# A change to a kernel

A Trainium2 kernel in Tile for eight cores. Each change is traced through the code before it is run; then its result is given, and at the end why.

## The inputs

From the reference program:

~~~python
kernel_name = 'mk_seq_postln_d1_jaxref_r8_ef3ef9'
_drawn_inputs = setup_float32
def setup_float32(seed: int=0):
    np.random.seed(seed)
    _w = jnp.asarray
    def _L0_attn_setup():
        import jax, jax.numpy as jnp
        import numpy as np
        HIDDEN = 512
        NHQ = 32
        NHKV = 8
        HEAD_DIM = HIDDEN // NHQ
        THETA = 10000.0
        def _rope(x, theta_base):
            b, h, s, d = x.shape
            inv_freq = 1.0 / theta_base ** (jnp.arange(0, d, 2, dtype=jnp.float32)[:d // 2] / d)
            freqs = jnp.arange(s, dtype=jnp.float32)[:, None] * inv_freq[None, :]
            cos = jnp.cos(freqs).astype(x.dtype)
            sin = jnp.sin(freqs).astype(x.dtype)
            x1, x2 = (x[..., :d // 2], x[..., d // 2:])
            return jnp.concatenate([x1 * cos - x2 * sin, x2 * cos + x1 * sin], axis=-1)
        key = jax.random.key(0)
        ks = jax.random.split(key, 5)
        std = 1.0 / np.sqrt(HIDDEN)
        x = jax.random.normal(ks[0], (2, 256, HIDDEN), dtype=jnp.float32)
        Wq = jax.random.normal(ks[1], (HIDDEN, HIDDEN), dtype=jnp.float32) * std
        Wk = jax.random.normal(ks[2], (HIDDEN, NHKV * HEAD_DIM), dtype=jnp.float32) * std
        Wv = jax.random.normal(ks[3], (HIDDEN, NHKV * HEAD_DIM), dtype=jnp.float32) * std
        Wo = jax.random.normal(ks[4], (HIDDEN, HIDDEN), dtype=jnp.float32) * std
        return {'x': x, 'Wq': Wq, 'Wk': Wk, 'Wv': Wv, 'Wo': Wo}
    _L0_attn_in = _L0_attn_setup()
    def _L0_ffn_setup():
        import jax, jax.numpy as jnp
        import numpy as np
        TOP_K = 2
        key = jax.random.key(0)
        k0, k1, k2 = jax.random.split(key, 3)
        B, S, D, H, E = (4, 256, 512, 512, 8)
        sc = 1.0 / np.sqrt(D).astype(np.float32)
        x = jax.random.normal(k0, (B, S, D), dtype=jnp.float32)
        W_gate = jax.random.normal(k1, (D, E), dtype=jnp.float32) * sc
        b_gate = jnp.zeros((E,), dtype=jnp.float32)
        W_e = jax.random.normal(k2, (E, D, H), dtype=jnp.float32) * sc
        b_e = jnp.zeros((E, H), dtype=jnp.float32)
        return {'x': x, 'W_gate': W_gate, 'b_gate': b_gate, 'W_e': W_e, 'b_e': b_e}
    _L0_ffn_in = _L0_ffn_setup()
    _d = {'L0_attn_x': _L0_attn_in['x'], 'L0_attn_Wq': _L0_attn_in['Wq'], 'L0_attn_Wk': _L0_attn_in['Wk'], 'L0_attn_Wv': _L0_attn_in['Wv'], 'L0_attn_Wo': _L0_attn_in['Wo'], 'L0_ffn_W_gate': _L0_ffn_in['W_gate'], 'L0_ffn_b_gate': _L0_ffn_in['b_gate'], 'L0_ffn_W_e': _L0_ffn_in['W_e'], 'L0_ffn_b_e': _L0_ffn_in['b_e']}
    _x0 = _d['L0_attn_x']
    _d['L0_attn_x'] = jax.random.normal(jax.random.fold_in(jax.random.key(0), 1), (2, 1024, 512), dtype=_x0.dtype)
    del _x0
    return _d
def setup_float32(seed=0):
    import zlib
    import numpy as np
    out = dict(_drawn_inputs(seed))
    spreads = {'L0_ffn_b_gate': (0.0, 0.1), 'L0_ffn_b_e': (0.0, 0.1)}
    factors = {}
    for name, (base, spread) in spreads.items():
        noise = np.random.default_rng([zlib.crc32(name.encode()), seed]).standard_normal(out[name].shape)
        drawn = base * np.exp(spread * noise) if base else spread * noise
        out[name] = jnp.asarray(drawn.astype(out[name].dtype))
    for name, factor in factors.items():
        out[name] = (out[name] * factor).astype(out[name].dtype)
    return out
def setup_inputs():
    return {k: jnp.asarray(v).astype(jnp.bfloat16) for k, v in setup_float32(0).items()}
~~~

## The kernel

This version passes the check below.

~~~python
from contextlib import ExitStack
import ml_dtypes
import numpy as np
import concourse.bass as bass
from concourse import mybir
from concourse.libnrt import PhysicalAddress, get_dma_mask_from_physical, logical_to_physical_core_id
BF = mybir.dt.bfloat16
F32 = mybir.dt.float32
F16 = mybir.dt.float16
ALU = mybir.AluOpType
ACTF = mybir.ActivationFunctionType
ENG = mybir.EngineType
AX = mybir.AxisListType
S, D, NH, NKV, HD, E = 1024, 512, 32, 8, 16, 8
P = 128
def input_shard_spec():
    return {"L0_attn_x": ("core_a", None, None)}
def _tables():
    inv = 1.0 / 10000.0 ** (np.arange(0, HD, 2, dtype=np.float32) / HD)
    fr = np.arange(S, dtype=np.float32)[:, None] * inv[None, :]
    cos, sin = np.cos(fr), np.sin(fr)
    cosf = np.concatenate([cos, cos], 1)
    sinf = np.concatenate([-sin, sin], 1)
    c = np.arange(256)
    kt = np.zeros((5, P, 256), np.float32)
    for i in range(5):
        tok = 4 * c + i if i < 4 else 4 * (32 * (c // 128) + c % 32) + c % 128 // 32
        for j in range(4):
            kt[i, 32 * j:32 * j + 16] = cosf[tok].T
            kt[i, 32 * j + 16:32 * j + 32] = sinf[tok].T
    qt = np.zeros((4, P, 2, 32), np.float32)
    for i in range(4):
        t = 4 * (128 * np.arange(2)[None, :] + np.arange(128)[:, None]) + i
        qt[i, :, :, :16] = cosf[t]
        qt[i, :, :, 16:] = sinf[t]
    m, j, r, g = np.ogrid[:64, :2, :4, :32]
    tm = np.stack([np.where(4 * (32 * j + g) + r <= 4 * m + i, 0.0, -1e30).reshape(64, 256) for i in range(4)])
    mk = np.zeros((4, P, 32), np.float32)
    for i in range(4):
        for r in range(4):
            for g in range(32):
                mk[i, 32 * r + g] = (4 * g + r <= 4 * np.arange(32) + i)
    return kt, qt.reshape(4, P, 64), mk, tm
def kernel(tc, ins, outs):
    nc = tc.nc
    x, out = ins["L0_attn_x"], outs[0]
    Wq, Wk, Wv, Wo = (ins["L0_attn_" + n] for n in ("Wq", "Wk", "Wv", "Wo"))
    Wg, bg, We, be = (ins["L0_ffn_" + n] for n in ("W_gate", "b_gate", "W_e", "b_e"))
    kt_np, qt_np, mk_np, tm_np = _tables()
    bfnp = ml_dtypes.bfloat16
    tab_d = nc.inline_tensor(np.concatenate([
        kt_np[:4].astype(np.float16).view(np.uint16), np.broadcast_to(kt_np[4:].astype(np.float16).view(np.uint16), (4, P, 256)),
        mk_np.astype(bfnp).view(np.uint16), qt_np.astype(np.float32).view(np.uint16)], 2), name="tables")
    tmask_d = nc.inline_tensor(tm_np.astype(bfnp), name="tmaskd")
    pid = nc.partition_id()
    ii = pid & 3
    b4 = pid & 4
    with ExitStack() as st:
        cst = st.enter_context(tc.sbuf_pool(name="cst", bufs=1))
        wk2 = st.enter_context(tc.sbuf_pool(name="wk2", bufs=2))
        ppool = st.enter_context(tc.sbuf_pool(name="pp", bufs=6))
        rpool = st.enter_context(tc.sbuf_pool(name="rp", bufs=6))
        psO = st.enter_context(tc.psum_pool(name="psO", bufs=1))
        psM = st.enter_context(tc.psum_pool(name="psM", bufs=3))
        st_ps = st.enter_context(ExitStack())
        pz = {"z": None, "s": st_ps.enter_context(tc.psum_pool(name="psS", bufs=2))}
        idf = cst.tile([P, P + 64], BF, name="ident_sb")
        ident = idf[:, 0:P]
        fold = idf[:, P:P + 64]
        x_sb = cst.tile([64, 4, D], BF, name="x_sb")
        Wk_sb = cst.tile([P, 4, 128], BF, name="Wk_sb")
        Wv_sb = cst.tile([P, 4, 128], BF, name="Wv_sb")
        Wq_sb = cst.tile([P, 4, D], BF, name="Wq_sb")
        tab = cst.tile([P, 672], mybir.dt.uint16, name="tab_sb")
        ktab = tab[:, 0:512].bitcast(F16).rearrange("p (t n) -> p t n", t=2)
        mask = tab[:, 512:544].bitcast(BF)
        qtab = tab[:, 544:672].bitcast(F32).rearrange("p (t n) -> p t n", t=2)
        xo = cst.tile([P, 2, D], BF, name="xo")
        ones = cst.tile([P, P], BF, name="ones")
        Wo_sb = cst.tile([P, 4, D], BF, name="Wo_sb")
        Wg_sb = cst.tile([P, 4, E], BF, name="Wg_sb")
        We_sb = cst.tile([P, E, 4, D], BF, name="We_sb")
        bgb = cst.tile([P, E], BF, name="bgb")
        bE = cst.tile([P, D], BF, name="bE")
        wTs = [cst.tile([P, 64], BF, name=f"wT{i}") for i in range(2)]
        avg = cst.tile([P, P], F32, name="avg")
        nb2 = cst.tile([P, 4, D], BF, name="nb2")
        warm = cst.tile([P, 512], BF, name="warm")
        scr = cst.tile([P, 1], F32, name="scr")
        mhalf = cst.tile([P, 1], F32, name="mhalf")
        half = cst.tile([P, 1], F32, name="half")
        epsc = cst.tile([P, 1], F32, name="epsc")
        nc.vector.memset(warm[:], 0.0)
        nc.vector.memset(mhalf[:], -0.5)
        xon = x.rearrange("o (t p r) d -> t p (o r) d", t=2, p=P, r=4)
        Wqv = Wq.rearrange("(p k) n -> p k n", p=P)
        def load(eng, *which):
            for w in which:
                eng.dma_start(out=dmas[w][0], in_=dmas[w][1])
        dmas = dict(
            x=(x_sb[:].rearrange("p r d -> p (r d)"), x.rearrange("o (p r) d -> p (o r) d", r=4)[0:64]),
            Wk=(Wk_sb[:], Wk.rearrange("(p k) n -> p k n", p=P)),
            xo0=(xo[:, 0:1], xon[0][:, bass.ds(ii, 1), :]), xo1=(xo[:, 1:2], xon[1][:, bass.ds(ii, 1), :]),
            Wq0=(Wq_sb[:, :, 0:256], Wqv[:, :, 0:256]), Wq1=(Wq_sb[:, :, 256:512], Wqv[:, :, 256:512]),
            tab=(tab[:], tab_d[bass.ds(ii, 1), :, :].rearrange("o p n -> (o p) n")),
            Wv=(Wv_sb[:], Wv.rearrange("(p k) n -> p k n", p=P)), Wo=(Wo_sb[:], Wo.rearrange("(k p) n -> p k n", p=P)),
            Wg=(Wg_sb[:], Wg.rearrange("(p k) n -> p k n", p=P)), be=(bE[0:E], be[:, :]),
            bg=(bgb[:], bg.rearrange("(o e) -> o e", o=1).to_broadcast([P, E])))
        for h in range(2):
            dmas[f"nb{h}"] = (nb2[64 * h:64 * h + 64], be.rearrange("(q h) n -> h q n", h=2)[h:h + 1].to_broadcast([64, 4, D]))
        for e in range(E):
            dmas[f"We{e}"] = (We_sb[:, e], We[e].rearrange("(p k) n -> p k n", p=P))
        def warmup(n, wps=None):
            if wps is None:
                wps = psM.tile([P, 512], F32, name="wps", tag="m")[:]
            for i in range(n):
                nc.tensor.matmul(wps, lhsT=warm[:, 0:P], rhs=warm[:, 0:wps.free_size()], start=True, stop=True)
        Vaug = cst.tile([P, 8, 8, 32], BF, name="Vaug")
        WkE = cst.tile([P, 4, 8, 2, HD], BF, name="WkE")
        xT = cst.tile([P, 4, 2, P], BF, name="xT")
        xq = [cst.tile([P, 4, P], BF, name=f"xq{t}") for t in range(2)]
        KT0 = cst.tile([P, 2, 2, P], BF, name="KT0")
        kvm = [cst.tile([P, 3, 64 + 64 * i], BF, name=f"kvm{i}") for i in range(2)]
        kve = [cst.tile([P, 8, 3, 64 + 64 * i], BF, name=f"kve{i}") for i in range(2)]
        sel = [cst.tile([P, 3, 2 + 2 * i, P], BF, name=f"sel{i}") for i in range(2)]
        QT = [cst.tile([P, 2, 4, P], BF, name=f"QT{t}") for t in range(2)]
        WoC = cst.tile([P, 4, D], BF, name="WoC")
        mxd = cst.tile([P, 4, 64], BF, name="mxd")
        O_tok = [cst.tile([P, D], BF, name=f"O_tok{s}") for s in range(4)]
        wmean = cst.tile([P, 4], F32, name="wmean")
        pinv = cst.tile([P, 1], BF, name="pinv")
        ninv = cst.tile([P, 1], BF, name="ninv")
        xhl = cst.tile([P, 4], F32, name="xhl")
        wtree = cst.tile([P, 2, 512], F32, name="wtree")
        junk = cst.tile([P, D], BF, name="junk")
        land = [cst.tile([64, 8, 2 if i == 0 else 1, D], BF, name=f"land{i}") for i in range(3)]
        groups = [list(range(8))]
        mine = cst.tile([1, 1], F32, name="mine")
        every = cst.tile([1, 8, 1], F32, name="every")
        good = cst.tile([1, 1], mybir.dt.int32, name="good")
        rcpA = cst.tile([64, 8, 16], F32, name="rcpA")
        nmask = cst.tile([P, 32], F32, name="nmask")
        tmask = cst.tile([64, 256], BF, name="tmask")
        shared = [l[:] for l in land]
        st_cc = st.enter_context(ExitStack())
        cc = st_cc.enter_context(tc.collective(replica_groups=groups, shared_outs=shared + [every[:]] + [k[:] for k in kve], sems=6))
        def key_rows(j, hf, hs):
            if j < 2:
                return KT0[hs, hf, j]
            return sel[0][hs, hf, j - 2] if j < 4 else sel[1][hs, hf, j - 4]
        def x_tr(r, act):
            ps = psM.tile([P, 4, 2, 64], BF, name="xps", tag="m")
            for k in range(4):
                for u in range(2):
                    nc.tensor.transpose(ps[:, k, u], x_sb[:, r + u, k::4], ident[0:64, 0:64])
            o = xT[:].rearrange("p k b (r g) -> p k r b g", r=4)
            eng = nc.scalar.copy if act else nc.vector.tensor_copy
            for u in range(2):
                eng(out=o[:, :, r + u], in_=ps[:, :, u].rearrange("p k (b g) -> p k b g", b=2))
        def xq_tr(t, act):
            ps = psM.tile([P, 4, P], BF, name="xqps", tag="m")
            for k in range(4):
                nc.tensor.transpose(ps[:, k], xo[:, t, k::4], ident)
            (nc.scalar.copy if act else nc.vector.tensor_copy)(out=xq[t][:], in_=ps[:])
        qps, qds = {}, {}
        def q_proj(t, f):
            qps[t, f] = psM.tile([P, 256], F32, name="qp", tag="m")
            for k in range(4):
                nc.tensor.matmul(qps[t, f][:], lhsT=xq[t][:, k], rhs=Wq_sb[:, k, 256 * f:256 * f + 256], start=k == 0, stop=k == 3)
        def q_rope(t, f, between=None):
            qa = wk2.tile([P, 16, HD], F32, name="qa")
            qb = wk2.tile([P, 16, HD], F32, name="qb")
            qd = qds[t, f] = wk2.tile([P, 4, 4, 2, HD], BF, name="qd")
            qpv = qps[t, f][:].rearrange("p (h d) -> p h d", h=16)
            cosb = qtab[:, t, 0:16].unsqueeze(1).to_broadcast([P, 16, HD])
            s0 = qtab[:, t, 16:24].unsqueeze(1).to_broadcast([P, 16, 8])
            s1 = qtab[:, t, 24:32].unsqueeze(1).to_broadcast([P, 16, 8])
            nc.vector.tensor_tensor(out=qa[:], in0=qpv, in1=cosb, op=ALU.mult)
            nc.vector.tensor_tensor(out=qb[:, :, 0:8], in0=qpv[:, :, 8:16], in1=s0, op=ALU.mult)
            nc.vector.tensor_tensor(out=qb[:, :, 8:16], in0=qpv[:, :, 0:8], in1=s1, op=ALU.mult)
            if between:
                between()
            nc.vector.tensor_tensor(out=qd[:, :, :, 0, :].rearrange("p q j d -> p j q d"),
                                    in0=qa[:].rearrange("p (j q) d -> p j q d", j=4),
                                    in1=qb[:].rearrange("p (j q) d -> p j q d", j=4), op=ALU.add)
            qdf = qd[:].rearrange("p q j c d -> p (q j) c d")
            nc.vector.tensor_copy(out=qdf[:, :, 1, :], in_=qdf[:, :, 0, :])
        def q_tr(t, f, act):
            qtp = psM.tile([P, 4, P], BF, name="qtp", tag="m")
            qdv = qds[t, f][:].rearrange("p q j c d -> p q (j c d)")
            for q in range(4):
                nc.tensor.transpose(qtp[:, q], qdv[:, q], ident)
            (nc.scalar.copy if act else nc.vector.tensor_copy)(out=QT[t][:, f], in_=qtp[:])
        kps = {}
        def k_proj(hf):
            kp = kps[hf] = psM.tile([P, 256], F32, name="kp", tag="m")
            for k in range(4):
                nc.tensor.matmul(kp[:], lhsT=WkE[:, k, 4 * hf:4 * hf + 4].rearrange("p g c d -> p (g c d)"),
                                 rhs=xT[:, k].rearrange("p b q -> p (b q)"), start=k == 0, stop=k == 3)
        def k_fin(hf):
            nc.vector.tensor_tensor(out=KT0[:, hf].rearrange("p b q -> p (b q)"), in0=kps[hf][:], in1=ktab[:, 1], op=ALU.mult)
        def v_proj(act):
            vp = psM.tile([P, 2, 128], F32, name="vp", tag="m")
            for jb in range(2):
                for k in range(4):
                    nc.tensor.matmul(vp[:, jb], lhsT=xT[:, k, jb], rhs=Wv_sb[:, k], start=k == 0, stop=k == 3)
            (nc.scalar.copy if act else nc.vector.tensor_copy)(out=Vaug[:, 0:2, :, 0:16].rearrange("p j g d -> p (j g) d"),
                                                               in_=vp[:].rearrange("p j (g d) -> p (j g) d", g=8))
        def kv_own(t):
            n = 64 + 64 * t
            kp = psM.tile([P, 3, n], F32, name="kvp", tag="m")
            for c in range(3):
                for k in range(4):
                    w = WkE[:, k, 4 * c:4 * c + 4].rearrange("p g c d -> p (g c d)") if c < 2 else Wv_sb[:, k]
                    nc.tensor.matmul(kp[:, c], lhsT=w, rhs=xq[t][:, k, P - n:P], start=k == 0, stop=k == 3)
            tab = ktab[:, 0, 64 + 64 * t:128 + 128 * t].unsqueeze(1).to_broadcast([P, 2, n])
            nc.vector.tensor_tensor(out=kvm[t][:, 0:2], in0=kp[:, 0:2], in1=tab, op=ALU.mult)
            nc.vector.tensor_copy(out=kvm[t][:, 2], in_=kp[:, 2])
            cc.remote_dma_broadcast_einops(kve[t][:], kvm[t][:], remote_sem=cc.sems[4 + t], repeat="R p c f -> S p R c f")
        def kv_take(t):
            cc.wait_inc(cc.sems[4 + t], 16, acquire=[kve[t][:]])
            src = kve[t][:, bass.ds(b4, 4)].rearrange("p r c (b g) -> p (c b) r g", g=32)
            nc.vector.tensor_copy(out=sel[t][:].rearrange("p c b (r g) -> p (c b) r g", r=4), in_=src)
        def v_tr(t, act):
            n = 2 + 2 * t
            ps = psM.tile([P, n, P], BF, name="vtp", tag="m")
            for b in range(n):
                nc.tensor.transpose(ps[:, b], sel[t][:, 2, b], ident)
            (nc.scalar.copy if act else nc.vector.tensor_copy)(out=Vaug[:, n:2 * n, :, 0:16].rearrange("p j g d -> p (j g) d"),
                                                               in_=ps[:].rearrange("p j (g d) -> p (j g) d", g=8))
        def wo_mean_act(k):
            nc.scalar.activation(out=junk[:], in_=Wo_sb[:, k], func=ACTF.Copy, scale=-1.0 / D, accum_out=wmean[:, k:k + 1])
        wsrc = [Wo_sb[:, 2:4]]
        def wo_mean(part):
            for i in range(1) if part == 0 else range(1, 9):
                n = 256 >> i
                nxt = wtree[:, :, 512 - 2 * n:512 - n]
                nc.gpsimd.tensor_tensor(out=nxt, in0=wsrc[0][:, :, 0:n], in1=wsrc[0][:, :, n:2 * n], op=ALU.add)
                wsrc[0] = nxt
            if part:
                nc.gpsimd.tensor_scalar(out=wmean[:, 2:4], in0=wsrc[0].rearrange("p k o -> p (k o)"), scalar1=-1.0 / D, scalar2=0.0, op0=ALU.mult, op1=ALU.add)
        def wo_center(k):
            for c in (k, k + 1):
                nc.gpsimd.tensor_scalar(out=WoC[:, c], in0=Wo_sb[:, c], scalar1=wmean[:, c:c + 1], scalar2=1.0, op0=ALU.add, op1=ALU.mult)
        def x_mean():
            mp = psM.tile([P, 4], F32, name="mp", tag="m")
            for s in range(4):
                for h in range(2):
                    for k in range(4):
                        nc.tensor.matmul(mp[64 * h:64 * h + 64, s:s + 1], lhsT=xq[s // 2][:, k, 64 * (s % 2):64 * (s % 2) + 64], rhs=ninv[:],
                                         start=k == 0, stop=k == 3)
            hi = wk2.tile([P, 4], BF, name="xhi")
            nc.vector.tensor_copy(out=hi[:], in_=mp[:])
            nc.vector.tensor_copy(out=xhl[0:64], in_=hi[0:64])
            nc.vector.tensor_tensor(out=xhl[64:128], in0=mp[64:128], in1=hi[64:128], op=ALU.subtract)
            nc.gpsimd.tensor_tensor(out=mxd[:], in0=fold.unsqueeze(1).to_broadcast([P, 4, 64]),
                                    in1=xhl[:].unsqueeze(2).to_broadcast([P, 4, 64]), op=ALU.mult)
        pts, OTt = {}, {}
        def diag_mask(eng, pt):
            pm = pt[:, :, :, 0:128].rearrange("p u q (b n) -> p (u q) b n", b=2)[:, :, :, 0:32]
            eng.tensor_tensor(out=pm, in0=pm, in1=mask.unsqueeze(1).unsqueeze(1).to_broadcast([P, 8, 2, 32]), op=ALU.mult)
        def scores(g, on_dve=False):
            s, hf, pr = g
            t, h = divmod(s, 2)
            q0 = 64 * h
            dgl = pr == s
            nB = 32 if dgl else 64
            w = 64 + nB
            sps = []
            for jp in range(2):
                sp = pz["s"].tile([P, 2, 512], F32, name="sp", tag="s")
                spv = sp[:, :, 0:4 * w].rearrange("p u (q n) -> p u q n", q=4)
                sps.append(spv)
                for b in range(2):
                    j = 2 * pr + b
                    o0, n = (0, 64) if b == 0 else (64, nB)
                    for u in range(2):
                        jj = 2 * jp + u
                        nc.tensor.matmul(spv[:, u, :, o0:o0 + n], lhsT=key_rows(j, hf, slice(32 * jj, 32 * jj + 32)),
                                         rhs=QT[t][32 * jj:32 * jj + 32, hf, :, q0 + 64 - n:q0 + 64], start=True, stop=True)
            pts[g] = []
            for jp in range(2):
                pt = ppool.tile([P, 2, 4, 128], BF, name="pt")
                nc.scalar.activation(out=pt[:, :, :, 0:w], in_=sps[jp], func=ACTF.Exp, scale=0.25)
                if dgl and not on_dve and jp == 0:
                    diag_mask(nc.gpsimd, pt)
                pts[g].append(pt)
        def pv(g):
            s, hf, pr = g
            nB = 32 if pr == s else 64
            if hf == 0 and pr == 0:
                OTt[s] = psO.tile([P, 2, 4, 64], F32, name="OTs")
            OT = OTt[s][:, hf]
            for b in range(2):
                j = 2 * pr + b
                o0, n = (0, 64) if b == 0 else (64, nB)
                for jj in range(4):
                    nc.tensor.matmul(OT[32 * jj:32 * jj + 32, :, 64 - n:64], lhsT=Vaug[:, j, 4 * hf + jj, :],
                                     rhs=pts[g][jj // 2][:, jj % 2, :, o0:o0 + n], start=j == 0, stop=j == 2 * s + 1)
        def o_fin(s, hf, act):
            ots = wk2.tile([P, 4, 64], BF, name="ots")
            (nc.scalar.copy if act else nc.vector.tensor_copy)(out=ots[:], in_=OTt[s][:, hf])
            def rest():
                otp = psM.tile([64, 4, 4, 32], BF, name="otp", tag="m")
                for q in range(4):
                    for c in (0, 32):
                        nc.tensor.transpose(otp[c:c + 32, q].rearrange("p j c -> p (j c)"), ots[:, q, c:c + 32], ident)
                rcp = rcpA[:, 2 * s + hf].rearrange("p (q j o) -> p q j o", q=4, o=1)
                nc.vector.reciprocal(out=rcp, in_=otp[:, :, :, 16:17])
                ov = O_tok[s][0:64].rearrange("p (f j q d) -> p f q j d", f=2, j=4, q=4)
                nc.vector.tensor_tensor(out=ov[:, hf], in0=otp[:, :, :, 0:16], in1=rcp.to_broadcast([64, 4, 4, 16]), op=ALU.mult)
            return rest
        def ffn(blk, tail, sums=False):
            segs = (blk,)
            W = 64
            nz = E // 2
            outs_ = [slice(0, 64), slice(64, P)]
            quad = [slice(c, c + 32) for c in range(0, P, 32)]
            y2 = land[0][:, 0, blk] if blk < 2 else land[blk - 1][:, 0, 0]
            v = {}
            def a(hs=(0, 1)):
                if hs[0] == 0:
                    v["OTn"] = wk2.tile([P, 4, W], BF, name="OTn")
                k0, n = 2 * hs[0], 2 * len(hs)
                o2 = psM.tile([P, n, W], F32, name="o2", tag="m")
                for k in range(n):
                    nc.tensor.matmul(o2[:, k], lhsT=O_tok[blk][:, 128 * (k0 + k):128 * (k0 + k) + 128], rhs=ident[:, 0:64], start=True, stop=True)
                (nc.scalar.copy if tail else nc.vector.tensor_copy)(out=v["OTn"][:, k0:k0 + n], in_=o2[:])
            def b0():
                sT = v["sT"] = psM.tile([P, 4, W], F32, name="sT", tag="m")
                own = slice(64 * (blk % 2), 64 * (blk % 2) + 64)
                nc.tensor.matmul(sT[:], lhsT=ones[:], rhs=mxd[:, blk].unsqueeze(1).to_broadcast([P, 4, 64]), start=True, stop=False)
                for k in range(4):
                    nc.tensor.matmul(sT[:, k], lhsT=xo[:, blk // 2, k::4], rhs=ident[:, own], start=False, stop=False)
                b_wo(0)
            def b_wo(hf):
                for k in range(4):
                    for c in (2 * hf, 2 * hf + 1):
                        nc.tensor.matmul(v["sT"][:, k], lhsT=WoC[:, c, k::4], rhs=v["OTn"][:, c], start=False, stop=k == 3 and c == 3)
            def b1():
                b_wo(1)
                sT = v["sT"]
                xh = v["xh"] = wk2.tile([P, 2, 4, W], BF, name="xh")
                v["sq"] = wk2.tile([P, 4, W], BF, name="sq")
                if tail:
                    for k in (0, 2):
                        nc.vector.tensor_copy(out=xh[:, 0, k:k + 2], in_=sT[:, k:k + 2])
                    nc.scalar.activation(out=v["sq"][:], in_=xh[:, 0], func=ACTF.Square)
                else:
                    nc.vector.tensor_copy(out=xh[:, 0], in_=sT[:])
                    nc.gpsimd.tensor_tensor(out=v["sq"][:], in0=xh[:, 0], in1=xh[:, 0], op=ALU.mult)
                nc.vector.tensor_tensor(out=xh[:, 1], in0=sT[:], in1=xh[:, 0], op=ALU.subtract)
            def b():
                b0()
                b1()
            def gate():
                lp = v["lp"] = psM.tile([P, E + 1], F32, name="lp", tag="m")
                for k in range(4):
                    for c, hs in enumerate(quad):
                        nc.tensor.matmul(lp[hs, E:E + 1], lhsT=v["sq"][:, k, 32 * (c % 2):32 * (c % 2) + 32], rhs=pinv[:], start=k == 0, stop=False)
                for a_ in range(2):
                    for k in range(4):
                        for c, hs in enumerate(quad):
                            nc.tensor.matmul(lp[hs, 0:E], lhsT=v["xh"][:, a_, k, 32 * (c % 2):32 * (c % 2) + 32], rhs=Wg_sb[:, k], start=False, stop=a_ == 1 and k == 3)
                sd = v["sd"] = wk2.tile([P, 1], F32, name="sd")
                if tail:
                    nc.scalar.activation(out=sd[:], in_=lp[:, E:E + 1], func=ACTF.Sqrt, bias=epsc[:])
                else:
                    ve = wk2.tile([P, 1], F32, name="ve")
                    nc.vector.tensor_scalar(out=ve[:], in0=lp[:, E:E + 1], scalar1=1e-5, scalar2=None, op0=ALU.add)
                    nc.gpsimd.tensor_tensor(out=sd[:], in0=ve[:], in1=half[:], op=ALU.pow)
            def lg():
                lg = v["lg"] = wk2.tile([P, E], F32, name="lg")
                nc.vector.scalar_tensor_tensor(out=lg[:], in0=bgb[:], scalar=v["sd"][:], in1=v["lp"][:, 0:E], op0=ALU.mult, op1=ALU.add)
            def top2(*beside):
                beside = list(beside) + [lambda: None] * 3
                lg = v["lg"]
                m8 = wk2.tile([P, 8], F32, name="m8")
                nc.vector.max(out=m8[:], in_=lg[:])
                beside[0]()
                nc.vector.memset(m8[:, 2:8], 3.0e38)
                beside[1]()
                lr = wk2.tile([P, E], F32, name="lr")
                nc.vector.match_replace(out=lr[:], in_to_replace=m8[:], in_values=lg[:], imm_value=-3.0e38)
                beside[2]()
                w = wk2.tile([P, E], F32, name="w")
                nc.vector.tensor_tensor(out=w[:], in0=lg[:], in1=lr[:], op=ALU.not_equal)
                v["wb"] = wk2.tile([P, E], BF, name="wb")
                nc.vector.tensor_scalar(out=v["wb"][:], in0=w[:], scalar1=v["sd"][:], scalar2=0.5, op0=ALU.mult, op1=ALU.mult)
                dg = v["dg"] = wk2.tile([P, nz, W], BF, name="dg")
                for h, hs in enumerate(outs_):
                    nc.gpsimd.tensor_tensor(out=dg[hs], in0=hfold[hs].unsqueeze(1).to_broadcast([64, 4, 64]),
                                            in1=w[hs, h::2].unsqueeze(2).to_broadcast([64, 4, 64]), op=ALU.mult)
            def z(p, ks=(0, 1, 2, 3)):
                if ks[0] == 0:
                    v["z", p] = (pz["z"].tile([P, D], F32, name="zz", tag="z") if tail or blk == 2 and p == 3 and pz["z"] else psM.tile([P, D], F32, name="zp", tag="m"))[:]
                zp = v["z", p]
                for k in ks:
                    for c, hs in enumerate(quad):
                        nc.tensor.matmul(zp[hs], lhsT=v["xh"][:, 0, k, 32 * (c % 2):32 * (c % 2) + 32], rhs=We_sb[:, 2 * p + c // 2, k], start=k == 0, stop=k == 3)
            def nbs():
                v["nbs"] = wk2.tile([P, D], BF, name="nbs")
                nc.gpsimd.tensor_scalar(out=v["nbs"][:], in0=nb2[:, 2], scalar1=v["sd"][:], scalar2=1.0, op0=ALU.mult, op1=ALU.mult)
            def zc(p):
                v["zc", p] = wk2.tile([P, D], BF, name="zc")
                nc.scalar.copy(out=v["zc", p][:], in_=v["z", p])
            def r(p):
                v["r", p] = rpool.tile([P, D], BF, name="r")
                if ("zc", p) in v:
                    nc.vector.tensor_tensor(out=v["r", p][:], in0=v["zc", p][:], in1=v["nbs"][:], op=ALU.max)
                    return
                nc.vector.scalar_tensor_tensor(out=v["r", p][:], in0=nb2[:, p], scalar=v["sd"][:], in1=v["z", p],
                                               op0=ALU.mult, op1=ALU.max)
            def y(p):
                for h in range(2):
                    for c in (0, 32):
                        nc.tensor.matmul(v["yh"][h][c:c + 32], lhsT=v["dg"][:, p, c:c + 32], rhs=v["r", p][:, 256 * h:256 * h + 256], start=False, stop=p == nz - 1)
            def wbias():
                wtp = psM.tile([E, W], F32, name="wtp", tag="m")
                nc.tensor.matmul(wtp[:], lhsT=v["wb"][:], rhs=hfold[:], start=True, stop=True)
                wT = v["wT"] = wTs[blk % 2]
                (nc.scalar.copy if tail else nc.vector.tensor_copy)(out=wT[0:E], in_=wtp[:])
            def y0i():
                if tail:
                    v["yh"] = [psM.tile([W, 256], F32, name="yph", tag="m")[:] for _ in range(2)]
                else:
                    v["yp"] = psM.tile([P, 256], F32, name="yp", tag="m")
                    v["yh"] = [v["yp"][hs] for hs in outs_]
                for k in range(4):
                    for h in range(2):
                        for c in (0, 32):
                            nc.tensor.matmul(v["yh"][h][c:c + 32, k::4], lhsT=v["xh"][:, 0, k, c:c + 32], rhs=ident[:, 64 * h:64 * h + 64], start=k == 0, stop=False)
            def y0b():
                for h in range(2):
                    for c in (0, 32):
                        nc.tensor.matmul(v["yh"][h][c:c + 32], lhsT=v["wT"][:, c:c + 32], rhs=bE[:, 256 * h:256 * h + 256], start=False, stop=False)
            def y0():
                y0i()
                y0b()
            def fin():
                rs = v["rs"] = wk2.tile([P, 1], F32, name="rs")
                if not tail:
                    ysb = v["ysb"] = wk2.tile([P, 256], F32, name="ysb")
                    if sums:
                        v["st"] = wk2.tile([P, 2], F32, name="st")
                        sqj = wk2.tile([P, 256], BF, name="sqj")
                        nc.scalar.activation(out=ysb[:], in_=v["yp"][:], func=ACTF.Copy, accum_out=v["st"][:, 0:1])
                        nc.scalar.activation(out=sqj[:], in_=ysb[:], func=ACTF.Square, accum_out=v["st"][:, 1:2])
                        e2()
                    else:
                        nc.scalar.copy(out=ysb[:], in_=v["yp"][:])
                    return
                bs = wk2.tile([W, 2, 6], F32, name="bst")
                mv = v["mv"] = wk2.tile([W, 2], F32, name="mv")
                v2 = wk2.tile([W, 1], F32, name="v2t")
                for h in range(2):
                    nc.vector.bn_stats(out=bs[:, h], in_=v["yh"][h])
                nc.vector.bn_aggr(out=mv[:], in_=bs[:])
                nc.scalar.activation(out=v2[:], in_=mv[:, 1:2], func=ACTF.Sqrt, bias=v["e2"][0:W])
                nc.vector.reciprocal(out=rs[0:W], in_=v2[:])
            def fin1():
                st_ = v["st"] = wk2.tile([P, 2], F32, name="st")
                bs = wk2.tile([P, 6], F32, name="bs")
                nc.vector.bn_stats(out=bs[:], in_=v["ysb"][:])
                nc.vector.bn_aggr(out=st_[:], in_=bs[:])
                e2()
                nc.vector.scalar_tensor_tensor(out=st_[:, 1:2], in0=st_[:, 0:1], scalar=st_[:, 0:1], in1=st_[:, 1:2], op0=ALU.mult, op1=ALU.add)
            def join0():
                v["sp"] = psM.tile([P, 2], F32, name="stp", tag="m")
                for hs in quad:
                    nc.tensor.matmul(v["sp"][hs], lhsT=avg[:, hs], rhs=v["st"][:], start=True, stop=True)
            def join1():
                v["mv"] = wk2.tile([P, 2], F32, name="mvj")
                nc.vector.tensor_scalar(out=v["mv"][:], in0=v["sp"][:], scalar1=1.0 / 256 if sums else 1.0, scalar2=None, op0=ALU.mult)
            def join2():
                v["v2"] = wk2.tile([P, 1], F32, name="v2")
                nc.vector.scalar_tensor_tensor(out=v["v2"][:], in0=v["mv"][:, 0:1], scalar=v["mv"][:, 0:1], in1=v["mv"][:, 1:2], op0=ALU.mult, op1=ALU.subtract)
            def join3():
                nc.vector.tensor_tensor(out=v["v2"][:], in0=v["e2"][:], in1=v["v2"][:], op=ALU.subtract)
                nc.gpsimd.tensor_tensor(out=v["rs"][:], in0=v["v2"][:], in1=mhalf[:], op=ALU.pow)
            def join():
                for f in (join0, join1, join2, join3):
                    f()
            def e2():
                v["e2"] = wk2.tile([P, 1], F32, name="e2")
                nc.vector.scalar_tensor_tensor(out=v["e2"][:], in0=v["sd"][:], scalar=1e-5, in1=v["sd"][:], op0=ALU.mult, op1=ALU.mult)
            def fin2(act=False):
                mv, rs = v["mv"], v["rs"]
                if act == "pool":
                    nm = wk2.tile([P, 1], F32, name="nm2")
                    nc.gpsimd.tensor_tensor(out=nm[:], in0=mv[:, 0:1], in1=rs[:], op=ALU.mult)
                    nc.gpsimd.tensor_scalar(out=nm[:], in0=nm[:], scalar1=-1.0, scalar2=0.0, op0=ALU.mult, op1=ALU.add)
                    for h, hs in enumerate(outs_):
                        nc.gpsimd.tensor_scalar(out=y2[:, 256 * h:256 * h + 256], in0=v["ysb"][hs], scalar1=rs[hs], scalar2=nm[hs], op0=ALU.mult, op1=ALU.add)
                    return
                if act:
                    nm = wk2.tile([P, 1], F32, name="nm2")
                    nc.gpsimd.tensor_tensor(out=nm[:], in0=mv[:, 0:1], in1=rs[:], op=ALU.mult)
                    nc.gpsimd.tensor_scalar(out=nm[:], in0=nm[:], scalar1=-1.0, scalar2=0.0, op0=ALU.mult, op1=ALU.add)
                    for h, hs in enumerate(outs_):
                        nc.scalar.activation(out=y2[:, 256 * h:256 * h + 256], in_=v["ysb"][hs], func=ACTF.Identity, bias=nm[hs], scale=rs[hs])
                    return
                if tail:
                    nm = wk2.tile([W, 1], F32, name="nm")
                    nc.vector.tensor_scalar(out=nm[:], in0=mv[:, 0:1], scalar1=rs[0:W], scalar2=-1.0, op0=ALU.mult, op1=ALU.mult)
                    nc.scalar.activation(out=y2[:, 256:512], in_=v["yh"][1], func=ACTF.Identity, bias=nm[:], scale=rs[0:W])
                    nc.vector.tensor_scalar(out=y2[:, 0:256], in0=v["yh"][0], scalar1=mv[:, 0:1], scalar2=rs[0:W], op0=ALU.subtract, op1=ALU.mult)
                    return
                for h, hs in enumerate(outs_):
                    nc.vector.tensor_scalar(out=y2[:, 256 * h:256 * h + 256], in0=v["ysb"][hs], scalar1=mv[hs, 0:1], scalar2=rs[hs], op0=ALU.subtract, op1=ALU.mult)
            L = lambda f, *a_: (lambda: f(*a_))
            d = dict(nbs=nbs, y0i=y0i, y0b=y0b, join0=join0, join1=join1, join2=join2, join3=join3, e2=e2, lg=lg, a=a, a0=L(a, (0,)), a1=L(a, (1,)), b=b, b0=b0, b1=b1, fin2a=L(fin2, True), fin2p=L(fin2, "pool"), gate=gate, top2=top2, wbias=wbias, y0=y0, fin=fin, fin1=fin1, join=join, fin2=fin2)
            for p in range(nz):
                d.update({f"z{p}a": L(z, p, (0, 1)), f"z{p}b": L(z, p, (2, 3)), f"z{p}": L(z, p), f"r{p}": L(r, p), f"c{p}": L(y, p), f"zc{p}": L(zc, p)})
            return d
        ov = out.rearrange("b (c i) d -> b c i d", i=4)
        def send(k, cc, last):
            for arm in tc.SwitchCoreId([ENG.Pool, ENG.SP] + ([ENG.Activation] if last else []), n=128):
                rank = arm.logical % 8
                phys = [logical_to_physical_core_id(arm.logical - rank + r, arm.node_id_4) for r in range(8)]
                inc = sum(bin(get_dma_mask_from_physical(phys[r], phys[0])).count("1") for r in range(1, 8))
                if rank == 0:
                    cc.wait_entry_barrier(synchronizes=[land[k][:]])
                    cc.wait_inc(cc.sems[k], inc, acquire=[land[k][:]])
                    for b in range(2):
                        for u in range(land[k].shape[2]):
                            c0 = 64 * (k + 1) if k else 64 * u
                            (nc.scalar if last and b else nc.sync).dma_start(out=ov[b, c0:c0 + 64], in_=land[k][:, 4 * b:4 * b + 4, u])
                else:
                    dst = PhysicalAddress.from_phys(logical_to_physical_core_id(arm.logical - rank, arm.node_id_4))
                    cc.remote_dma(land[k][:, rank], land[k][:, 0], remote_sem=cc.sems[k], pid=dst.pnc, routing_id=dst.rid,
                                  dma_engine_mask=get_dma_mask_from_physical(arm.pa.phys, dst.phys))
        def flag():
            cl = wk2.tile([64, 8, 16], F32, name="cl")
            okb = wk2.tile([64, 8, 16], BF, name="okb")
            nc.vector.tensor_scalar(out=cl[:], in0=rcpA[:], scalar1=1e-30, scalar2=1e25, op0=ALU.max, op1=ALU.min)
            nc.vector.tensor_tensor(out=okb[:], in0=cl[:], in1=rcpA[:], op=ALU.is_equal)
            fps = psO.tile([1, 128], F32, name="OTs")
            nc.tensor.matmul(fps[:], lhsT=ones[0:64, 0:1], rhs=okb[:].rearrange("p a b -> p (a b)"), start=True, stop=True)
            nc.vector.tensor_reduce(out=mine[:], in_=fps[:], op=ALU.add, axis=AX.X)
            cc.remote_dma_broadcast_einops(every[:], mine[:], remote_sem=cc.sems[3], repeat="R p f -> S p R f")
        def spread():
            cc.wait_inc(cc.sems[3], 16, acquire=[every[:]])
            tot = wk2.tile([1, 1], F32, name="tot")
            nc.vector.tensor_reduce(out=tot[:], in_=every[:].rearrange("p a b -> p (a b)"), op=ALU.add, axis=AX.X)
            nc.vector.tensor_copy(out=good[:], in_=tot[:])
        def row_max(s, hf):
            t, h = divmod(s, 2)
            mx = wk2.tile([64, 4, 4, 1], F32, name="mx")
            for q in range(4):
                for jj in range(4):
                    hs = slice(32 * jj, 32 * jj + 32)
                    sp = pz["s"].tile([64, 2, 512], F32, name="sp", tag="s")
                    nk = 2 * s + 2
                    for j in range(nk):
                        nc.tensor.matmul(sp[:, j // 4, 128 * (j % 4):128 * (j % 4) + 128], lhsT=QT[t][hs, hf, q, 64 * h:64 * h + 64],
                                         rhs=key_rows(j, hf, hs), start=True, stop=True)
                    spf = sp[:].rearrange("p a b -> p (a b)")
                    nc.vector.tensor_tensor(out=spf[:, 256 * s:256 * s + 256], in0=spf[:, 256 * s:256 * s + 256], in1=tmask[:], op=ALU.add)
                    nc.vector.tensor_reduce(out=mx[:, q, jj], in_=spf[:, 0:256 * s + 256], op=ALU.max, axis=AX.X)
            mt = wk2.tile([64, 4, 4, 32], BF, name="mt")
            nc.vector.memset(mt[:], 0.0)
            nc.vector.tensor_scalar(out=mx[:], in0=mx[:], scalar1=-1.0, scalar2=None, op0=ALU.mult)
            for c in range(3):
                nc.vector.tensor_copy(out=mt[:, :, :, c:c + 1], in_=mx[:])
                if c < 2:
                    nc.vector.tensor_tensor(out=mx[:], in0=mx[:], in1=mt[:, :, :, c:c + 1], op=ALU.subtract)
            mp = psM.tile([P, 4, 64], BF, name="mrp", tag="m")
            for q in range(4):
                nc.tensor.transpose(mp[:, q], mt[:, q].rearrange("p j c -> p (j c)"), ident[0:64, 0:64])
            mrows = wk2.tile([P, 4, 64], BF, name="mrows")
            nc.vector.tensor_copy(out=mrows[:], in_=mp[:])
            return mrows
        def safe_scores(g, mrows):
            s, hf, pr = g
            t, h = divmod(s, 2)
            q0 = 64 * h
            dgl = pr == s
            nB = 32 if dgl else 64
            pts[g] = []
            for jp in range(2):
                sp = pz["s"].tile([P, 2, 512], F32, name="sp", tag="s")
                spv = sp[:].rearrange("p u (q n) -> p u q n", q=4)
                for u in range(2):
                    hs = slice(64 * jp + 32 * u, 64 * jp + 32 * u + 32)
                    for b in range(2):
                        o0, n = (0, 64) if b == 0 else (64, nB)
                        nc.tensor.matmul(spv[:, u, :, o0:o0 + n], lhsT=key_rows(2 * pr + b, hf, hs), rhs=QT[t][hs, hf, :, q0 + 64 - n:q0 + 64],
                                         start=b == 0, stop=False)
                        nc.tensor.matmul(spv[:, u, :, o0:o0 + n], lhsT=ones[hs], rhs=mrows[hs, :, 64 - n:64], start=False, stop=b == 1)
                    if dgl:
                        for b in range(2):
                            pm = spv[:, u, :, 64 * b:64 * b + 32]
                            nc.vector.tensor_tensor(out=pm, in0=pm, in1=nmask.unsqueeze(1).to_broadcast([P, 4, 32]), op=ALU.add)
                pt = ppool.tile([P, 2, 4, 128], BF, name="pt")
                for b in range(2):
                    cs = slice(64 * b, 64 * b + (64 if b == 0 else nB))
                    nc.scalar.activation(out=pt[:, :, :, cs], in_=spv[:, :, :, cs], func=ACTF.Exp, scale=0.25)
                pts[g].append(pt)
        def safe():
            nc.sync.dma_start(out=tmask[:], in_=tmask_d[bass.ds(ii, 1), :, :].rearrange("o p n -> (o p) n"))
            nc.vector.tensor_scalar(out=nmask[:], in0=mask, scalar1=1.0, scalar2=1e30, op0=ALU.subtract, op1=ALU.mult)
            pz["z"] = None
            with tc.psum_pool(name="psS2", bufs=2) as pz["s"], tc.collective(replica_groups=groups, shared_outs=shared, sems=3) as c2:
                for s in range(4):
                    for hf in range(2):
                        mrows = row_max(s, hf)
                        for pr in range(s + 1):
                            safe_scores((s, hf, pr), mrows)
                            pv((s, hf, pr))
                        o_fin(s, hf, True)()
                for k in range(4):
                    p = ffn(k, False)
                    for n in "a b gate lg top2 wbias y0 z0 r0 c0 z1 r1 c1 z2 r2 c2 z3 r3 c3 fin fin1 join fin2".split():
                        p[n]()
                    if k:
                        send(k - 1, c2, False)
        def guard():
            v = nc.values_load(good[0:1, 0:1], min_val=0, max_val=65536)
            with tc.If(v != 65536):
                safe()
        def hold(*which):
            nc.gpsimd.memset(We_sb[0:1, int(which[0][2]), 0, 0:1], 0.0)
            load(nc.sync, *which)
        def nb_neg():
            for q in range(4):
                nc.gpsimd.tensor_scalar(out=nb2[:, q], in0=nb2[:, q], scalar1=-1.0, scalar2=0.0, op0=ALU.mult, op1=ALU.add)
        hfold = cst.tile([P, 64], BF, name="hfold")
        grp = [(s, hf, pr) for s in range(4) for hf in range(2) for pr in range(s + 1)]
        F = [ffn(k, k == 3, k == 2) for k in range(4)]
        plan = {}
        def pro(slot, *items):
            plan.setdefault(slot, []).extend([lambda f=f, a=a: f(*a) for f, *a in items])
        def ff(slot, k, names):
            plan.setdefault(slot, []).extend([F[k][n] for n in names.split()])
        pro("0a", (x_mean,), (wo_center, 2), (wo_center, 0), (warmup, 2))
        pro("1x", (kv_take, 0))
        pro("1a", (v_tr, 0, False), (q_proj, 1, 0), (q_rope, 1, 0))
        pro("2b", (nb_neg,), (q_tr, 1, 0, False), (q_proj, 1, 1))
        ff("2b", 0, "a")
        ff("3a", 0, "b")
        pro("4a", (q_rope, 1, 1))
        pro("5x", (kv_take, 1))
        for slot, k, names in (
                ("4a", 0, "z0 gate"), ("5a", 0, "lg r0 z1 r1"), ("5b", 0, "top2"),
                ("6a", 0, "z2 wbias r2"), ("7a", 1, "a"), ("7a", 0, "z3 r3"), ("8a", 1, "b"), ("9a", 0, "y0 c0 c1 c2 c3 fin"), ("9b", 0, "fin1"),
                ("10a", 1, "z0 gate"), ("11a", 1, "lg r0 z1 r1"), ("11b", 1, "top2"), ("11a", 0, "join"), ("12b", 0, "fin2p"),
                ("12a", 1, "z2a wbias"), ("12b", 2, "a"), ("13a", 1, "z2b r2"), ("13a", 2, "b"), ("14a", 1, "z3 r3"), ("15a", 1, "y0 c0 c1 c2 c3 fin"), ("15b", 1, "fin1"),
                ("16a", 2, "z0 gate"), ("16a", 1, "join"), ("16b", 2, "lg r0 top2"), ("17a", 2, "z1 r1"), ("17b", 1, "fin2p"),
                ("18a", 2, "z2 wbias"), ("18b", 2, "r2")):
            ff(slot, k, names)
        pro("5b", (v_tr, 1, True))
        pro("7x", (q_tr, 1, 1, False))
        with tc.manual_schedule(engines={ENG.PE, ENG.Activation, ENG.DVE, ENG.Pool, ENG.SP}):
            load(nc.scalar, "x", "Wq0", "Wk")
            load(nc.sync, "xo0", "tab", "Wq1", "Wv", "xo1")
            nc.gpsimd.memset(ident, 1.0)
            nc.gpsimd.affine_select(out=ident, in_=ident, pattern=[[1, P]], compare_op=ALU.is_equal, fill=0.0, base=0, channel_multiplier=-1)
            for h in range(2):
                hs = slice(64 * h, 64 * h + 64)
                nc.gpsimd.tensor_copy(out=fold[hs], in_=ident[hs, hs])
            nc.scalar.activation(out=scr[:], in_=mhalf[:], func=ACTF.Exp)
            nc.gpsimd.memset(Vaug[:, :, :, 16:32], 1.0)
            nc.gpsimd.memset(ones[:], 1.0)
            nc.gpsimd.memset(half[:], 0.5)
            nc.gpsimd.memset(epsc[:], 1e-5)
            nc.gpsimd.memset(ninv[:], -1.0 / D)
            nc.gpsimd.memset(pinv[:], 1.0 / D)
            warmup(6)
            nc.gpsimd.tensor_scalar(out=hfold[:], in0=fold, scalar1=0.5, scalar2=0.0, op0=ALU.mult, op1=ALU.add)
            for h in range(2):
                nc.gpsimd.tensor_copy(out=avg[:, 64 * h:64 * h + 64], in_=hfold[:])
            wkv = Wk_sb[:].rearrange("p k (g d) -> p (k g) d", g=8)
            we_ = WkE[:].rearrange("p k g c d -> p (k g) c d")
            nc.gpsimd.tensor_copy(out=we_[:, :, 0, :], in_=wkv)
            for t_ in [bE] + wTs:
                nc.gpsimd.memset(t_[:], 0.0)
            load(nc.sync, "Wo", "We0")
            for s in range(4):
                nc.gpsimd.memset(O_tok[s][64:128], 0.0)
            x_tr(0, False)
            x_tr(2, True)
            xq_tr(0, False)
            nc.vector.tensor_copy(out=we_[:, :, 1, 0:8], in_=wkv[:, :, 8:16])
            nc.vector.tensor_copy(out=we_[:, :, 1, 8:16], in_=wkv[:, :, 0:8])
            warmup(1)
            q_proj(0, 0)
            k_proj(0)
            q_rope(0, 0, lambda: k_fin(0))
            q_proj(0, 1)
            kv_own(0)
            hold("We1", "Wg", "bg", "be", "nb0", "nb1", "We2", "We3")
            q_tr(0, 0, True)
            xq_tr(1, True)
            q_rope(0, 1)
            scores(grp[0], True)
            wo_mean(0)
            k_proj(1)
            q_tr(0, 1, False)
            v_proj(True)
            wo_mean_act(0)
            wo_mean_act(1)
            k_fin(1)
            wo_mean(1)
            kv_own(1)
            hold("We4", "We5", "We6", "We7")
            rest = []
            on_dve = (0, 1, 11, 15, 19)
            for i, g in enumerate(grp[:-1]):
                s, hf, pr = g
                scores(grp[i + 1], i + 1 in on_dve)
                if pr == s:
                    if i in on_dve:
                        diag_mask(nc.vector, pts[g][0])
                    diag_mask(nc.vector, pts[g][1])
                for f in plan.get(f"{i}x", []) + rest + plan.get(f"{i}a", []):
                    f()
                pv(g)
                rest = [o_fin(s, hf, True)] if pr == s else []
                for f in plan.get(f"{i}b", []):
                    f()
        def run(k, names):
            for n in names.split():
                F[k][n]()
        with tc.manual_schedule(engines={ENG.PE, ENG.Activation, ENG.DVE, ENG.Pool}):
            diag_mask(nc.vector, pts[grp[-1]][0])
            diag_mask(nc.vector, pts[grp[-1]][1])
            send(0, cc, False)
            st_ps.close()
            pz["z"] = st_ps.enter_context(tc.psum_pool(name="psZ", bufs=4, reuse_waits="tile"))
            run(3, "a0")
            pv(grp[-1])
            rest = o_fin(3, 1, True)
            nc.scalar.activation(out=scr[:], in_=epsc[:], func=ACTF.Sqrt)
            run(2, "y0 c0")
            rest()
            run(2, "c1")
            run(3, "b0")
            run(2, "c2")
            run(3, "a1")
            run(2, "z3a")
            flag()
            run(3, "b1")
            run(2, "z3b r3")
            run(3, "z0 gate")
            run(2, "c3 fin")
            run(3, "z1 nbs lg top2 r0")
            run(3, "z2 zc2 r1")
            run(2, "join0 join1")
            run(3, "z3 r2")
            run(2, "join2 join3")
            run(3, "y0i wbias r3 c0 c1 y0b e2 c2 c3")
            run(2, "fin2p")
            send(1, cc, False)
            spread()
            run(3, "fin fin2")
            send(2, cc, True)
            st_ps.close()
            st_cc.close()
        guard()
~~~

## The check

Each version is built for the chip and then run in the instruction-level simulator with its race detector on. The run must end, and the outputs must be finite and agree with the reference within bounds. A version can fail by a data race, a semaphore race, a deadlock, NaN or inf, wrong values, a read of memory that it has not written, or a refusal by the build. The simulator fills memory that was never written with NaN and refuses most reads of bytes that still belong to an earlier tile. Tile gives a tile its slot at its first write; tiles of one tag take their slots in the order in which the code first writes them, while other ready work may be reordered; a deadlock over slots is found when the kernel is built.

## Change 1, to the kernel above

~~~diff
--- before.py
+++ after.py
@@ -642,11 +642,11 @@
         pro("4a", (q_rope, 1, 1))
         pro("5x", (kv_take, 1))
         for slot, k, names in (
-                ("4a", 0, "z0 gate"), ("5a", 0, "lg r0 z1 r1"), ("5b", 0, "top2"),
+                ("4a", 0, "z0 gate z1a"), ("5a", 0, "lg r0 z1b r1"), ("5b", 0, "top2"),
                 ("6a", 0, "z2 wbias r2"), ("7a", 1, "a"), ("7a", 0, "z3 r3"), ("8a", 1, "b"), ("9a", 0, "y0 c0 c1 c2 c3 fin"), ("9b", 0, "fin1"),
-                ("10a", 1, "z0 gate"), ("11a", 1, "lg r0 z1 r1"), ("11b", 1, "top2"), ("11a", 0, "join"), ("12b", 0, "fin2p"),
-                ("12a", 1, "z2a wbias"), ("12b", 2, "a"), ("13a", 1, "z2b r2"), ("13a", 2, "b"), ("14a", 1, "z3 r3"), ("15a", 1, "y0 c0 c1 c2 c3 fin"), ("15b", 1, "fin1"),
-                ("16a", 2, "z0 gate"), ("16a", 1, "join"), ("16b", 2, "lg r0 top2"), ("17a", 2, "z1 r1"), ("17b", 1, "fin2p"),
+                ("10a", 1, "z0 gate z1a"), ("11a", 1, "lg r0 z1b r1"), ("11b", 1, "top2"), ("11a", 0, "join"), ("12b", 0, "fin2p"),
+                ("12a", 1, "z2 wbias"), ("12b", 2, "a"), ("13a", 1, "r2"), ("13a", 2, "b"), ("14a", 1, "z3 r3"), ("15a", 1, "y0 c0 c1 c2 c3 fin"), ("15b", 1, "fin1"),
+                ("16a", 1, "join"), ("16a", 2, "z0 gate z1a"), ("16b", 2, "lg r0 top2"), ("17a", 2, "z1b r1"), ("17b", 1, "fin2p"),
                 ("18a", 2, "z2 wbias"), ("18b", 2, "r2")):
             ff(slot, k, names)
         pro("5b", (v_tr, 1, True))
~~~

### Trace

1. The diff, in order.
   - Slot 4a gains F0's `z1a`, and 5a's `z1` becomes `z1b`.
   - 10a and 11a do the same for F1.
   - 12a runs `z2` whole instead of `z2a`, and 13a keeps only `r2`.
   - 16a puts F1's `join` ahead of F2's `z0 gate z1a`, and 17a's `z1` becomes `z1b`.
   - Touched: psM tag "m" (3 slots), the zp, lp and sp tiles, and reads of `xh` and `We_sb`. There is no new semaphore or shape.

2. Do the names exist, and do the halves add up? `d.update({f"z{p}a": L(z, p, (0, 1)), f"z{p}b": L(z, p, (2, 3))...` covers p=1. `z` allocates only `if ks[0] == 0`, so `z1b` continues in `v["z", 1]`. Start comes at k=0 and stop at k=3, once in each of four 32-row quadrants. For blk 0, 1 and 2 with p=1 the psM branch is taken.

3. Can the open z1 group be damaged between its halves? The Trainium skill's PSUM page says a first matmul clears the written bits of its bank over the quadrants it writes. The zp tile `[P, D]` in F32 is 2048 bytes, a whole bank. The matmuls in between are pv into psO and scores into psS, both in other banks. z1b at k=2 therefore adds onto bits that k=0 set.

4. Slots at trip 4. `grp` numbers: 3 = (1,0,1), 4 = (1,1,0), 5 = (1,1,1).
   - Earlier "m" tiles are qtp, qp and o2 from 2b, and sT from 3a.
   - Trip 4 first runs `rest` (otp), then `q_rope(1, 1)`, which reads qp, and then z0, lp and z1.
   - z0 and lp stay live until `lg r0` in 5a, so z1 needs the third slot.
   - Could that slot's old tenant be waiting on something after z1a? qtp's copy, o2's copy, sT's subtract, otp's multiply and qp's three multiplies all stand before 4a's z0 in program order. None reads z1 or anything issued after it on PE.

5. Is a fourth tile asked for before `lg r0`? After z1a come pv(4), an empty 4b, scores(6), the masks and `kv_take(1)`. `rest` is empty because group 4 has pr 0 and s 1. Then come `lg`, `r0`, z1b and r1. No "m" tile lies between. `v_tr(1)` allocates in 5b, after r1. DVE's wait in `kv_take(1)` needs `kv_own(1)`, which every core issues before the loop, so z1's occupation of a slot blocks no sender.

6. Trip 10, F1. At trip 9 otp and F0's yp are allocated. yp is read by `nc.scalar.copy` in `fin`, before trip 10. Then z0, lp and z1 fill the three slots. Trip 10 and the head of trip 11 have no `rest`, since groups 9 and 10 are not diagonal. In 11a, `lg r0 z1b r1` stands before F0's `join`, and join0's sp is the next "m" tile. By then lp, z0 and z1 all have their readers issued.

7. Trip 12. `rest` writes otp, and then z2 and wtp follow. wtp's reader is the DVE copy within `wbias`. `12b` allocates o2 while z2 is still live until `r2` in 13a. That makes z2, o2 and one more slot, which otp or wtp has left. 13a runs r2 and then `b`, with sT. This is at most three, and `rest` is empty at 13.

8. Trip 16. `rest` (otp) is followed by join0's sp, read by join1, and then z0, lp and z1. Had `join` stayed after z1a, sp would have been a fourth tile with lp's reader only in 16b; the reordering removes that. join0 reads `v["st"]`, which `fin1` writes in 15b. 16b (`lg r0 top2`) takes no "m" tile. 17 has no `rest`, so z1b and r1 run before 18a's z2.

9. Does the moved `join` upset the wk2 pairs? F1's rs and e2 are made at 15a/15b. mvj and v2 are still written in the order F0, F1, F2. F2's `sd` takes the slot of F0's, whose last reader was F0's e2 in 9b. Pool now does F1's pow before F2's; join3 needs only DVE work issued before F2's gate.

10. Do the earlier z1a reads find data? `We2` and `We3` are loaded by the first `hold`, issued before the loop, and Tile orders the read after the DMA. The second hold brings We4 to We7 for z2 and z3, also before the loop. F0's `xh` comes from 3a, F1's from 8a, F2's from 13a, each before its z1a.

11. Weighing. The riskiest new access is z1a taking the third "m" slot while z0 and lp are held. It closes on `lg r0` coming before any further psM tile at trips 5, 11 and 16b, with `join` ahead of z0 at 16. The arithmetic per bank is unchanged. No fault was found; the forecast is that the version passes.

Verdict before the run: it passes the check (chance of passing: 93 in 100).

### Result

The version passed the check.

## Why change 1 passed

A near version deadlocked:

~~~text
concourse.bass_interp.DeadlockException: Deadlock detected!
Tile stp_1555 (needed by I-1556, InstMatmult from kernel.py::471) is waiting for a slot of tag 'm' of pool 'psM' (bufs=3); all of that tag's slots are held by lp_1493, zp_1476, zp_1546.
If the tiles on a line above must be live at the same time, raise bufs= for their tag or give some of them another tag.
Core 0, ins I-1557, InstMatmult from kernel.py::471 deadlocked waiting for instruction I-1556, InstMatmult from kernel.py::471 to start in instruction I-1557
Core 0, ins I-1558, InstMatmult from kernel.py::471 deadlocked waiting for instruction I-1556, InstMatmult from kernel.py::471 to start in instruction I-1558
[cut]
~~~

From that version to this one:

~~~diff
--- before.py
+++ after.py
@@ -647,5 +647,5 @@
                 ("10a", 1, "z0 gate z1a"), ("11a", 1, "lg r0 z1b r1"), ("11b", 1, "top2"), ("11a", 0, "join"), ("12b", 0, "fin2p"),
                 ("12a", 1, "z2 wbias"), ("12b", 2, "a"), ("13a", 1, "r2"), ("13a", 2, "b"), ("14a", 1, "z3 r3"), ("15a", 1, "y0 c0 c1 c2 c3 fin"), ("15b", 1, "fin1"),
-                ("16a", 2, "z0 gate z1a"), ("16a", 1, "join"), ("16b", 2, "lg r0 top2"), ("17a", 2, "z1b r1"), ("17b", 1, "fin2p"),
+                ("16a", 1, "join"), ("16a", 2, "z0 gate z1a"), ("16b", 2, "lg r0 top2"), ("17a", 2, "z1b r1"), ("17b", 1, "fin2p"),
                 ("18a", 2, "z2 wbias"), ("18b", 2, "r2")):
             ff(slot, k, names)
~~~

The tightest place is trip 16, where `psM` has `bufs=3` for tag "m". F2's `z0`, `lp` and the now early `z1` need all three slots together. Readers that can free one are issued only in "16b" (`lg`, which reads `lp`, and `r0`, which reads z0). `z1` is read by `r1` in "17a".

F1's `join` also asks for an "m" tile, `stp`. The line `("16a", 1, "join"), ("16a", 2, "z0 gate z1a")` lets it take a slot first; `join1`, which reads it, is written before `z0` and ahead of `lg` and `r0` on DVE, so its slot can be released to the tiles that follow.

The near version has the two entries in the other order. Its message says `stp_1555` waits for a slot of tag 'm' while `lp_1493`, `zp_1476` and `zp_1546` hold all three. From the names and the ascending numbers these are likely F2's z0, gate and z1 tiles. Code order then puts the readers that would free them behind `join1`, which needs `stp`: a cycle. The deciding rules are the stated Tile rule, that first writes of one tag follow code order into a fixed number of slots, and `tc.manual_schedule`, which keeps each listed engine's instructions in the order written, here DVE's `join1` ahead of `lg` and `r0`; the message shows the three slots held.

In the kernel before the change `join` also followed `z0 gate`, but only two "m" tiles were live, so `stp` was the third. At trips 4 and 10 no "m" tile is requested between `z1a` and `lg r0`.

The trace in hindsight. The forecast was right. Step 8 decided it: a `join` after `z1a` would need a fourth tile, which is what the near version's message reports.

One phrase in step 8 is false: "lp's reader only in 16b". `gate` already reads `lp[:, E:E+1]` into `ve` in 16a; `lg` in 16b is the last reader, so the slot is still held and the conclusion stands.

Steps 4 to 7 count at most three live "m" tiles at trips 4, 10 and 12, and the build's finding no deadlock agrees. The pass also settles for the simulator the open group of step 3 and the moved `join` of step 9, which leaves the order within each wk2 tag unchanged; neither was run on a chip. No step rested on left-out lines.

To carry over. When half of a PSUM accumulation is moved earlier, count the tiles of its tag that are live until their last readers, and place any other request for that tag before the group opens or after a reader that frees a slot.
